# A change to a kernel

A Trainium2 kernel in raw Bass. Each change is traced through the code before it is run; then its result is given, and at the end why.

## The inputs

From the reference program:

~~~python
kernel_name = 'mk_vit_tower_cls_d1_tok_img1024_r4_1d1ebd'
~~~

The reference program's inputs, by name, type and shape:

~~~text
x: float32 [32, 256, 256, 1]
cls_tok: float32 [1, 1, 256]
L0_tok_Wa: float32 [1024, 1]
L0_tok_ba: float32 [1]
L0_tok_Wd1: float32 [3072, 3]
L0_tok_bd1: float32 [3]
L0_tok_Wd2: float32 [12288, 3]
L0_tok_bd2: float32 [3]
L0_tok_Wd3: float32 [49152, 3]
L0_tok_bd3: float32 [3]
L0_attn_w_qkv: float32 [256, 16, 192]
L0_attn_b_qkv: float32 [16, 192]
L0_attn_w_out: float32 [16, 64, 256]
L0_attn_b_out: float32 [256]
L0_ffn_w_gate: float32 [1024, 256]
L0_ffn_w_up: float32 [1024, 256]
L0_ffn_w_down: float32 [256, 1024]
~~~

## The kernel

This version passes the check below. Parts that the changes do not touch are left out, as marked.

~~~python
from contextlib import ExitStack
import concourse.bass as bass
from concourse import mybir
ALU = mybir.AluOpType
ACT = mybir.ActivationFunctionType
AX = mybir.AxisListType
F32 = mybir.dt.float32
F16 = mybir.dt.float16
P = 128
IMAGES, SIDE = 32, 256
HEADS, DH = 16, 64
INNER = 1024
T = SIDE // P
KC = SIDE // P
PAIRS = HEADS // 2
CLS = P
KW = SIDE + 1
W0 = P + 1
SCOLS = W0 + KW
WSCALE = 64.0
MAGIC = 1.5 * 2.0 ** 23
# ... lines 22 to 44 stand in the diff
    def settle(self):
        self.eng.wait_ge(self.sem, self.base + self.n)
    def link(self, ins):
        self.mark(ins)
        self.settle()
def pt_use(h, start):
# ... lines 51 to 53 left out
def vit_layer(nc, x, cls_tok, Wa, ba, Wd1, bd1, Wd2, bd2, Wd3, bd3, w_qkv, b_qkv, w_out, b_out,
              w_gate, w_up, w_down, c_cos, c_sin, c_rel, c_mask, c_row, c_avg, c_eye, out):
    with ExitStack() as ctx:
# ... lines 57 to 62 left out
        bias = sb("bias", [P, HEADS, 2 * W0])
        avg = sb("avg", [P, 3, P])
        eye = sb("eye", [P, P])
        eye16 = sb("eye16", [P, P], F16)
        ones = sb("ones", [P, P])
# ... lines 68 to 73 left out
        wgu = sb("wgu", [P, KC, 2 * INNER], F16)
# ... lines 75 to 79 left out
        g1 = sb("g1", [P, 3, T * 2 * 128])
        g2 = sb("g2", [P, 3, T * 2 * 64])
        g3 = sb("g3", [P, 4, T * 2 * 32])
        gbias = sb("gbias", [P, 10])
        fac = sb("fac", [P, 9])
        negh = sb("negh", [P, 1])
        magic = sb("magic", [P, 1])
        wsc = sb("wsc", [P, 16])
        xin = sb("xin", [P, T, SIDE])
        d1 = sb("d1", [P, T, 2, 128])
        d2 = sb("d2", [P, T, 2, 64])
        d3 = sb("d3", [P, T, 2, 32])
        part = sb("part", [P, 10])
        vtmp = sb("vtmp", [P, 768])
        zz = sb("zz", [P, 10])
# ... lines 95 to 103 left out
        ve = sb("ve", [P, T])
        rstd = sb("rstd", [P, T])
        xn = sb("xn", [P, T, SIDE])
        dots = u0[:, :, :].rearrange("p t n -> p (t n)")
# ... lines 108 to 124 left out
        ve2 = sb("ve2", [P, T])
        rstd2 = sb("rstd2", [P, T])
        xq = sb("xq", [P, T, SIDE], F16)
        xqt = sb("xqt", [P, KC, SIDE], F16)
        es = sb("es", [P, 24])
        th = sb("th", [P, 2, 512])
        xn2 = th[:, 0, :].rearrange("p (t n) -> p t n", t=T)
        q2 = sb("q2", [P, INNER], F16)
# ... lines 133 to 147 left out
        gu = carve(INNER)
# ... lines 149 to 168 left out
        psum = [ctx.enter_context(nc.psum_tensor(f"bank{i}", [P, 512], F32)) for i in range(8)]
        s_bank, pt_bank, o_bank, b_bank, g_bank, u_bank = psum[0:2], psum[2:4], psum[4], psum[5], psum[6], psum[7]
# ... lines 171 to 177 left out
        x_in, d_ready, sum_ready = sem("x_in"), sem("d_ready"), sem("sum_ready")
        z_ready, ez_ready, u_ready, syn_ready = sem("z_ready"), sem("ez_ready"), sem("u_ready"), sem("syn_ready")
        var_ready, rstd_ready, h_ready, hr_ready = sem("var_ready"), sem("rstd_ready"), sem("h_ready"), sem("hr_ready")
        hr_moved, xn_ready, chain_a = sem("hr_moved"), sem("xn_ready"), sem("chain_a")
        xt_ready, xth_done, xtl_done = sem("xt_ready"), sem("xth_done"), sem("xtl_done")
        qk_ready, rq_ready, t1_done, t2_ready, qk_done = sem("qk_ready"), sem("rq_ready"), sem("t1_done"), sem("t2_ready"), sem("qk_done")
        rot_done = [sem("rot_done0"), sem("rot_done1")]
        v_ready, vf_ready, vh_done, vl_done = sem("v_ready"), sem("vf_ready"), sem("vh_done"), sem("vl_done")
        s_ready, t_done, e_done, pt_ready = sem("s_ready"), sem("t_done"), sem("e_done"), sem("pt_ready")
        hi_done, pt_free, pv_done, ao_ready, rinv_ready = sem("hi_done"), sem("pt_free"), sem("pv_done"), sem("ao_ready"), sem("rinv_ready")
        op_ready, h2_done, var2_ready, rstd2_ready = sem("op_ready"), sem("h2_done"), sem("var2_ready"), sem("rstd2_ready")
        xq_ready, xqt_ready, xqt_done, coeffs = sem("xq_ready"), sem("xqt_ready"), sem("xqt_done"), sem("coeffs")
        g_ready, up_ready, th_done, gate_done, gu_done = sem("g_ready"), sem("up_ready"), sem("th_done"), sem("gate_done"), sem("gu_done")
        s2_ready, round_done, q2_ready, q2t_ready, q2t_done = sem("s2_ready"), sem("round_done"), sem("q2_ready"), sem("q2t_ready"), sem("q2t_done")
# ... lines 192 to 201 left out
            step(31, 1)
            step(32, 0)
            step(33, 1)
        def stages(s):
            if not isinstance(s, int):
                return True, True, True, True
# ... lines 208 to 213 stand in the diff
            return isinstance(i, int) and i == 0
        def rope_parts(par, g):
            if g < 4:
                return [(qt[par][:, 2 * g:2 * g + 2, :], slice(0, SIDE))]
            j = slice(2 * g - 8, 2 * g - 6)
            return [(kt[par][:, j, 0:P], slice(0, P)), (kt[par][:, j, P + 1:KW], slice(P, SIDE))]
        def weight_parts(wqk, wv, k):
            n = HEADS * DH
            for dst, q in ((wqk[:, k, 0:n], 0), (wqk[:, k, n:2 * n], 1), (wv[:, k, :], 2)):
                yield dst.rearrange("p (h d) -> p h d", h=HEADS), q
        block = ctx.enter_context(nc.Block())
        @block.sync
        def _(sp):
# ... lines 227 to 230 left out
            sp.dma_start(clsb, cls_tok[0, 0:1, :].broadcast_to([P, SIDE])).then_inc(const_in, 16)
            sp.dma_start(bo_row, b_out.unsqueeze(0)).then_inc(const_in, 16)
            for k, b in enumerate((bd1, bd2, bd3)):
                sp.dma_start(gbias[:, 3 * k:3 * k + 3], b.unsqueeze(0).broadcast_to([P, 3])).then_inc(const_in, 16)
            sp.dma_start(gbias[:, 9:10], ba.unsqueeze(0).broadcast_to([P, 1])).then_inc(const_in, 16)
# ... lines 236 to 249 left out
            sp.dma_start(rawd.rearrange("p (m n) -> p m n", n=INNER), w_down.rearrange("(m p) n -> p m n", p=P)).then_inc(ff_in, 16)
# ... lines 251 to 256 left out
            def rotate(b, g):
                sp.wait_ge(rq_ready, 8 * b + g + 1)
                fence(sp)
                if g >= 2 or not isinstance(b, int) or b > 0:
                    sp.wait_ge(qk_done, 8 * b + g - 1)
# ... lines 262 to 265 left out
            def step(s, par):
                has_a, has_b, has_c, has_e = stages(s)
                for k in range(SLOTS):
                    if k == 0 and has_c:
# ... lines 270 to 274 left out
                        sp.dma_start(hr2[:, 1 - par, :], hr[:, 1 - par, :]).then_inc(hr_moved, 16)
                    if k == 1 and (not isinstance(s, int) or s + 2 < IMAGES):
                        sp.wait_ge(d_ready, s + 2)
# ... lines 278 to 294 left out
        def _(pool):
            pool.memset(ones[:, :], 1.0).then_inc(fill_done, 1)
            pool.memset(negh[:, :], -0.5).then_inc(fill_done, 1)
            pool.memset(magic[:, :], MAGIC).then_inc(fill_done, 1)
            for l in range(3):
                pool.memset(fac[:, 3 * l:3 * l + 3], (0.125, 0.25, 0.5)[l]).then_inc(fill_done, 1)
            pool.memset(g3[:, 3, :], 0.0).then_inc(fill_done, 1)
            pool.wait_ge(fill_done, 2)
            pool.wait_ge(cls_var, 1)
            pool.tensor_tensor(rstd[:, 0:1], ve[:, 0:1], negh[:, :], ALU.pow).then_inc(cls_rstd, 1)
            pool.wait_ge(prep_done, 1)
            def coefficients(a):
                pool.wait_ge(x_in, 16 * (a + 1))
                if not isinstance(a, int) or a > 0:
                    pool.wait_ge(u_ready, a)
                pool.tensor_tensor(d1[:, :, 0, :], xin[:, :, 0::2], xin[:, :, 1::2], ALU.add).then_inc(coeffs, 1)
                pool.tensor_tensor(d1[:, :, 1, :], xin[:, :, 0::2], xin[:, :, 1::2], ALU.subtract).then_inc(coeffs, 1)
                pool.wait_ge(coeffs, 4 * a + 2)
                pool.tensor_tensor(d2[:, :, 0, :], d1[:, :, 0, 0::2], d1[:, :, 0, 1::2], ALU.add).then_inc(coeffs, 1)
                pool.tensor_tensor(d2[:, :, 1, :], d1[:, :, 0, 0::2], d1[:, :, 0, 1::2], ALU.subtract).then_inc(coeffs, 1)
                pool.wait_ge(coeffs, 4 * a + 4)
                pool.tensor_tensor(d3[:, :, 0, :], d2[:, :, 0, 0::2], d2[:, :, 0, 1::2], ALU.add)
                pool.tensor_tensor(d3[:, :, 1, :], d2[:, :, 0, 0::2], d2[:, :, 0, 1::2], ALU.subtract).then_inc(d_ready, 1)
# ... lines 318 to 323 stand in the diff
                        g = QK_SLOT.index(k - 1)
                        pool.wait_ge(rot_done[g % 2], 256 * s + 64 * (g // 2 + 1))
                        r = rot[:, g % 2]
                        pool.tensor_tensor(r, r, sin[:, :].unsqueeze(1).broadcast_to([P, 2, SIDE]), ALU.mult).then_inc(t2_ready, 1)
                        pool.wait_ge(t1_done, 8 * s + g + 1)
                        pool.wait_ge(t2_ready, 8 * s + g + 1)
                        for dst, cols in rope_parts(par, g):
                            ins = pool.tensor_tensor(dst, dst, rot[:, g % 2, :, cols], ALU.add)
                        ins.then_inc(qk_done, 1)
                    if has_b and k in V_SLOT:
                        v = V_SLOT.index(k)
                        t, n = v // 2, v % 2
# ... lines 336 to 347 stand in the diff
                        obb = ob[:, :].unsqueeze(1).broadcast_to([P, T, SIDE])
                        pool.wait_ge(h_ready, s + 2)
                        pool.tensor_tensor(hr[:, 1 - par, :].rearrange("p (t n) -> p t n", t=T), hh[:, :, :], obb, ALU.add).then_inc(hr_ready, 1)
            coefficients(0)
            each_step(pool, step)
        @block.scalar
        def _(act):
            def identity(dst, src, **kw):
                return act.activation(dst, src, ACT.Identity, **kw)
            def exps(c, h):
                r = tp[:, h % 4]
                for t in range(T):
                    act.wait_ge(t_done, 32 * c + 2 * h + t + 1)
                    cols = r[:, 0:W0] if t == 0 else r[:, W0:SCOLS]
                    act.activation(cols, cols, ACT.Exp, bias=nm[:, t, h:h + 1], scale=-1.0,
                                   accum_out=rs[:, t, h:h + 1]).then_inc(e_done, 1)
# ... lines 364 to 372 left out
                if not first(c):
                    act.wait_ge(op_ready, c)
                hi_of(c, at_use(g, last), at_h[:, :, 2 * g:2 * g + 2, :],
                      pt_bank[at_use(g, last) % 2][:, :].rearrange("p (t j n) -> p t j n", t=T, j=2))
            def step(s, par):
                has_a, has_b, has_c, has_e = stages(s)
# ... lines 379 to 386 stand in the diff
                        act.activation(q2t[:, :, :].rearrange("p j n -> p (j n)"), g_bank[:, :].bitcast(F16), ACT.Copy).then_inc(q2t_done, 1)
# ... lines 388 to 393 stand in the diff
                    if has_b and k in QK_SLOT:
                        g = QK_SLOT.index(k)
                        act.wait_ge(qk_ready, 8 * s + g + 1)
                        if g >= 2 or not isinstance(s, int) or s > 0:
                            act.wait_ge(t1_done, 8 * s + g - 1)
                            act.wait_ge(rot_done[g % 2], 256 * s + 64 * (g // 2))
                        q_scale = 1.0 / WSCALE / (3 * DH) ** 0.5 if g < 4 else 1.0 / WSCALE
                        identity(rq[:, g % 2, 0], b_bank[:, 0:SIDE], bias=bqk[:, 2 * g:2 * g + 1], scale=q_scale)
                        ins = identity(rq[:, g % 2, 1], b_bank[:, SIDE:512], bias=bqk[:, 2 * g + 1:2 * g + 2], scale=q_scale)
                        ins.then_inc(rq_ready, 1)
                    if has_a and k == SUM_SLOT + 1:
                        act.wait_ge(z_ready, s + 2)
                        act.activation(ez[:, :], zz[:, :], ACT.Exp).then_inc(ez_ready, 1)
                    if has_c:
                        pt_hi(c, k, start)
                    if k == 2 and has_e and not start:
# ... lines 410 to 427 stand in the diff
                        if n >= 2 or not start:
                            act.wait_ge(gu_done, 4 * e + n - 1)
                        act.activation(th[:, n % 2], g_bank[:, :], ACT.Tanh, scale=es[:, 6 + n // 2:7 + n // 2]).then_inc(th_done, 1)
            act.preload_act_table(ACT.Exp)
            act.wait_ge(wq_in, 16 * 9)
            for k in range(KC):
                for dst, q in weight_parts(wqk_h, wv_h, k):
                    act.activation(dst, raw[:, k, :, q * DH:(q + 1) * DH], ACT.Copy, scale=WSCALE).then_inc(w_hi, 1)
            act.activation(wo_h[:, :, :], rawo, ACT.Copy, scale=WSCALE).then_inc(w_hi, 1)
            for u in range(6):
                act.wait_ge(turned, u + 1)
                src = psum[u % 2][:, :].bitcast(F16)
                if u < 4:
                    ins = act.activation(wgu[:, u % 2, (u // 2) * INNER:(u // 2 + 1) * INNER], src, ACT.Copy)
# ... lines 442 to 447 left out
        def _(pe):
# ... lines 449 to 455 left out
            for lvl, (w, n) in enumerate(((rd3, 128), (rd2, 64), (rd1, 32))):
                plus, minus = row[2 * lvl], row[2 * lvl + 1]
                for t in range(T):
                    rows = slice(t * P, (t + 1) * P)
                    for lohi in range(2):
# ... lines 461 to 463 left out
                        bank = psum[u % 8][:, 0:3 * n]
# ... lines 465 to 480 left out
            pe.matmul(psum[1][:, 0:3], ones[:, :], wsc[:, 0:3], start=True, stop=True).then_inc(cls_turned, 1)
# ... lines 482 to 496 left out
            pe.matmul(psum[6][:, 0:SIDE], ones[0:1, :], bo_row, start=False, stop=True).then_inc(ob_ready, 1)
            pe.wait_ge(mean_ready, 1)
            for w in range(3):
                pe.wait_ge(tern_ready, w + 1)
                for k in range(2):
# ... lines 502 to 504 left out
                    bank = psum[u % 2][:, :].bitcast(F16)
# ... lines 506 to 515 left out
            def scores(c, h, par, start):
                half = slice(64 * (h % 2), 64 * (h % 2) + 64)
                if not start or h >= 2:
                    pe.wait_ge(t_done, 32 * c + 2 * h - 2)
                j = h // 2
                bank = s_bank[h % 2]
                pe.matmul(bank[:, 0:W0], qt[par][half, j, 0:P], kt[par][half, j, 0:W0], start=True, stop=True)
                pe.matmul(bank[:, W0:SCOLS], qt[par][half, j, P:SIDE], kt[par][half, j, :], start=True, stop=True).then_inc(s_ready, 1)
# ... lines 524 to 542 left out
            def values(c, h, par, start):
# ... lines 544 to 548 left out
                feat = slice(h * DH, (h + 1) * DH)
                for t in range(T):
                    dst = o_bank[:, t * SIDE + (h % 4) * DH:t * SIDE + (h % 4 + 1) * DH]
                    blocks = [(0, 0)] if t == 0 else [(1, 0), (2, 1)]
                    for n, (pb, kb) in enumerate(blocks):
                        ins = split3(dst, (ptr_h[:, h % 2, pb, :], ptr_l[:, h % 2, pb, :]),
                                     (vh[par][:, kb, feat], vl[par][:, kb, feat]), n == 0, n == len(blocks) - 1)
                ins.then_inc(pv_done, 1)
            def step(s, par):
                has_a, has_b, has_c, has_e = stages(s)
                start = isinstance(s, int) and s == 1
                a, c, e, cp = s + 1, s - 1, s - 1, 1 - par
                for k in range(SLOTS):
# ... lines 562 to 576 stand in the diff
                        pe.wait_ge(xq_ready, e + 1)
                        for kc in range(KC):
                            for t in range(T):
# ... lines 580 to 592 stand in the diff
                            pe.wait_ge(vf_ready, 4 * s)
                        for kc in range(KC):
                            for t in range(T):
                                ins = pe.transpose(b_bank[:, kc * SIDE + t * P:kc * SIDE + (t + 1) * P], xn[:, t, kc * P:(kc + 1) * P], eye[:, :])
                        ins.then_inc(xt_ready, 1)
                    if has_b and k in QK_SLOT:
# ... lines 599 to 604 stand in the diff
                            chunk = slice((2 * g + i) * P, (2 * g + i + 1) * P)
                            for kc in range(KC):
                                ins = split3(b_bank[:, i * SIDE:(i + 1) * SIDE], (wqk_h[:, kc, chunk], wqk_l[:, kc, chunk]),
                                             (xt_h[:, kc, :], xt_l[:, kc, :]), kc == 0, kc == KC - 1)
# ... lines 609 to 617 stand in the diff
                        else:
                            pe.wait_ge(vf_ready, 4 * s + v)
                        t, cols = v // 2, slice((v % 2) * 512, (v % 2 + 1) * 512)
                        for kc in range(KC):
                            ins = split3(b_bank[:, :], (xt_h[:, kc, t * P:(t + 1) * P], xt_l[:, kc, t * P:(t + 1) * P]),
                                         (wv_h[:, kc, cols], wv_l[:, kc, cols]), kc == 0, kc == KC - 1)
# ... lines 624 to 630 stand in the diff
                        pe.matmul(b_bank[:, :], avg[:, 2, :], u3[:, :, :].rearrange("p t n -> p (t n)").unsqueeze(2).broadcast_to([P, T * 64, 4]), start=False, stop=True).then_inc(syn_ready, 1)
                    if has_c:
                        transposes(c, k, start)
                    if k == 2 and has_e and not start:
                        out_transposes(c - 1, 3, not has_c)
                    if has_c and k >= 6 and k % 4 == 2:
                        out_transposes(c, k // 4 - 1)
                    if has_e and k in OP_SLOT and not start:
                        t = OP_SLOT.index(k)
                        if t == 0:
                            pe.wait_ge(q2t_done, 2 * e)
                            pe.wait_ge(pt_free, 20 * (e - 1) + at_use(3, not has_c) + 1)
                        for j in range(PAIRS):
                            ins = split3(g_bank[:, t * SIDE:(t + 1) * SIDE], (at_h[:, t, j, :], at_l[:, t, j, :]),
# ... lines 645 to 663 stand in the diff
                            pe.wait_ge(gu_done, 4 * e + 4)
                        else:
                            pe.wait_ge(vf_ready, 4 * s + 2 if has_b else 4 * IMAGES)
                        pe.wait_ge(q2t_done, 2 * e + t + 1)
                        for j in range(INNER // P):
                            ins = pe.matmul((b_bank, u_bank)[t][:, 0:SIDE], q2t[:, j, :], wdn[:, j, :], start=j == 0, stop=j == INNER // P - 1)
                        ins.then_inc(down_ready, 1)
                    if has_c and k >= 1:
# ... lines 672 to 677 stand in the diff
            ts, tt, stt = dve.tensor_scalar, dve.tensor_tensor, dve.scalar_tensor_tensor
            prep_chain = Chain(dve, prep, 0)
            link, mark = prep_chain.link, prep_chain.mark
            dve.wait_ge(const_in, 16 * 15)
            link(dve.bn_stats(st[:, 0, :], clsb))
            link(dve.bn_aggr(mv[:, 0, :], st[:, 0, :]))
            ts(ve[:, 0:1], mv[:, 0, 1:2], 1e-5, None, ALU.add).then_inc(cls_var, 1)
            mark(dve.tensor_copy(eye16[:, :], eye[:, :]))
            for h in range(HEADS):
                slope = 2.0 ** (-0.5 * (h + 1)) * 8.0
                mark(stt(bias[:, h, :], rel, slope, mask, ALU.mult, ALU.add))
            dve.wait_ge(cls_rstd, 1)
            ts(xn2[:, 0, :], clsb, mv[:, 0, 0:1], rstd[:, 0:1], ALU.subtract, ALU.mult).then_inc(cls_normed, 1)
            for u in range(14):
                dve.wait_ge(spread_ready, u + 1)
                lvl, t, lohi = (u // 4, u // 2 % 2, u % 2) if u < 12 else (3, u - 12, 0)
                if lvl < 3:
                    n = 128 >> lvl
                    dst = (g1, g2, g3)[lvl][:, 0:3, :].rearrange("p o (t l c) -> p o t l c", t=T, l=2)[:, :, t, lohi, :]
# ... lines 697 to 703 left out
            for k, w in enumerate((rawg, rawu, rawd)):
                dve.tensor_reduce(wsc[:, k:k + 1], w, AX.X, ALU.add, apply_absolute_value=True).then_inc(abs_ready, 1)
            dve.wait_ge(cls_turned, 1)
            dve.tensor_copy(rot[:, 0, 0, :], psum[0][:, 0:KC * P]).then_inc(xct_ready, 1)
# ... lines 708 to 728 left out
            tt(vcls, psum[5][:, 0:PAIRS], bv[:, :], ALU.add).then_inc(vcls_ready, 1)
            link(ts(bqk[:, 0:PAIRS], bqk[:, 0:PAIRS], (3 * DH) ** -0.5, None, ALU.mult))
            for k, w in enumerate((rawg, rawu, rawd)):
# ... lines 732 to 735 left out
                ts(tern, w, -MAGIC, None, ALU.add).then_inc(tern_ready, 1)
# ... lines 737 to 743 left out
            dve.tensor_copy(gs[:, 40:41], magic[:, :]).then_inc(prep_done, 1)
            dve.wait_ge(prep_done, 1)
            ca, ce = Chain(dve, chain_a, CHAIN_A), Chain(dve, chain_e, CHAIN_E)
            def ttr(c, h, start):
                dve.wait_ge(s_ready, 16 * c + h + 1)
                if not start or h >= 4:
                    dve.wait_ge(pt_ready, 20 * c + pt_use(h - 4, start) + 1 if h >= 4 else 20 * c - 20 + pt_use(h + 12, False) + 1)
                fence(dve)
                r, bank = tp[:, h % 4], s_bank[h % 2]
                for t in range(T):
                    cols = slice(0, W0) if t == 0 else slice(W0, SCOLS)
                    b = bias[:, h, W0:2 * W0] if t == 0 else bias[:, h, 0:KW]
                    dve.tensor_tensor_reduce(r[:, cols], bank[:, cols], b, -1.0, 3.0e38, ALU.add, ALU.min,
                                             nm[:, t, h:h + 1]).then_inc(t_done, 1)
            def lo_of(c, use, dst, src, hi):
                dve.wait_ge(hi_done, 20 * c + use + 1)
                tt(dst, src, hi, ALU.subtract).then_inc(pt_free, 1)
# ... lines 761 to 763 left out
            def at_lo(c, g, last=False):
                feat = slice(2 * g, 2 * g + 2)
                lo_of(c, at_use(g, last), at_l[:, :, feat, :], pt_bank[at_use(g, last) % 2][:, :].rearrange("p (t j n) -> p t j n", t=T, j=2), at_h[:, :, feat, :])
            def normalise(c, g):
                dve.wait_ge(e_done, 32 * c + 8 * g + 8)
                dve.reciprocal(rinv[:, :, :], rs[:, :, 4 * g:4 * g + 4]).then_inc(rinv_ready, 1)
                dve.wait_ge(rinv_ready, 4 * c + g + 1)
                dve.wait_ge(pv_done, 16 * c + 4 * g + 4)
                if not first(c) or g >= 2:
# ... lines 773 to 781 stand in the diff
                           gs[:, 0:3].unsqueeze(2).broadcast_to([P, 3, 3]), ALU.subtract))
                ts(zz[:, 9:10], zz[:, 9:10], -1.0, None, ALU.mult).then_inc(z_ready, 1)
            def gate_scalars(a):
                dve.wait_ge(ez_ready, a + 1)
                ca.mark(dve.tensor_reduce(gs[:, 4:7], ez[:, 0:9].rearrange("p (l o) -> p l o", l=3), AX.X, ALU.add))
                ca.link(ts(gs[:, 7:8], ez[:, 9:10], 1.0, None, ALU.add))
                ca.link(dve.reciprocal(gs[:, 8:12], gs[:, 4:8]))
                fw = gs[:, 12:21]
                ca.link(tt(fw.rearrange("p (l o) -> p l o", l=3), ez[:, 0:9].rearrange("p (l o) -> p l o", l=3),
                           gs[:, 8:11].unsqueeze(2).broadcast_to([P, 3, 3]), ALU.mult))
                ca.link(tt(fw, fw, fac[:, :], ALU.mult))
                ca.mark(ts(gs[:, 21:24], gs[:, 14:21:3], -1.0, None, ALU.mult))
                ca.mark(tt(gs[:, 24:27], gs[:, 13:21:3], gs[:, 14:21:3], ALU.subtract))
                ca.mark(tt(gs[:, 27:30], gs[:, 14:21:3], gs[:, 13:21:3], ALU.subtract))
                ca.link(stt(gs[:, 30:31], gs[:, 11:12], 0.125, gs[:, 12:13], ALU.mult, ALU.subtract))
# ... lines 797 to 815 left out
            def combine_high(a):
# ... lines 817 to 824 left out
                stt(u1[:, :, 1::2], hi1, sc(29), w1, ALU.mult, ALU.add).then_inc(u_ready, 1)
            def norm_stats(chain, src, stats, agg, shifted, ready, index):
# ... lines 827 to 833 left out
                ts(shifted[:, :], agg[:, :, 1], 1e-5, None, ALU.add).then_inc(ready, 1)
            def quantise_tokens(e, ep):
                dve.wait_ge(rstd2_ready, e + 1)
# ... lines 837 to 839 left out
                ce.link(dve.tensor_reduce(es[:, 0:2], xn2[:, :, :], AX.X, ALU.max, apply_absolute_value=True))
                ce.link(ts(es[:, 0:2], es[:, 0:2], 1e-5, None, ALU.max))
                ce.link(dve.reciprocal(es[:, 2:4], es[:, 0:2]))
                ce.mark(ts(es[:, 4:6], es[:, 2:4], 127.0, None, ALU.mult))
                ce.mark(ts(es[:, 6:8], es[:, 0:2], wsc[:, 9:10], None, ALU.mult))
                ce.link(ts(es[:, 8:10], es[:, 0:2], wsc[:, 10:11], None, ALU.mult))
                ce.mark(tt(es[:, 10:12], es[:, 6:8], es[:, 8:10], ALU.mult))
            def round_tokens(e):
                ce.settle()
                for t in range(T):
                    ce.mark(ts(xn2[:, t, :], xn2[:, t, :], es[:, 4 + t:5 + t], MAGIC, ALU.mult, ALU.add))
                ce.settle()
                ts(xq[:, :, :], xn2[:, :, :], -MAGIC, None, ALU.add).then_inc(xq_ready, 1)
            def inner_scale(e, t):
                f = es[:, 10 + t:11 + t]
                ce.link(dve.tensor_reduce(es[:, 12 + t:13 + t], gu, AX.X, ALU.max, apply_absolute_value=True))
                ce.link(ts(es[:, 12 + t:13 + t], es[:, 12 + t:13 + t], f, 1e-5, ALU.mult, ALU.max))
                ce.link(dve.reciprocal(es[:, 14 + t:15 + t], es[:, 12 + t:13 + t]))
                ce.mark(ts(es[:, 20 + t:21 + t], es[:, 12 + t:13 + t], wsc[:, 11:12], None, ALU.mult))
                ts(es[:, 18 + t:19 + t], es[:, 14 + t:15 + t], f, 127.0, ALU.mult, ALU.mult).then_inc(s2_ready, 1)
            def step(s, par):
# ... lines 861 to 873 stand in the diff
                        stt(h2[:, ep, t, :], (b_bank, u_bank)[t][:, 0:SIDE], es[:, 20 + t:21 + t], h2[:, ep, t, :], ALU.mult, ALU.add).then_inc(out_ready, 1)
                        dve.wait_ge(out_ready, 2 * e + t + 1)
                        assert t == 0 or ce.n == CHAIN_E, ce.n
                    if has_e and not start and k == 1:
                        normalise(c - 1, 3)
                    if has_c and k >= 5 and k % 4 == 1:
                        normalise(c, k // 4 - 1)
                    if has_b and k == XT_SLOT:
                        dve.wait_ge(xth_done, s + 1)
                        tt(xt_l[:, :, :], b_bank[:, :].rearrange("p (k n) -> p k n", k=KC), xt_h[:, :, :], ALU.subtract).then_inc(xtl_done, 1)
                    if has_b and k in QK_SLOT:
                        g = QK_SLOT.index(k)
                        dve.wait_ge(rq_ready, 8 * s + g + 1)
                        for n, (dst, r) in enumerate(rope_parts(par, g)):
                            ins = tt(dst, rq[:, g % 2, :, r], cos[:, r].unsqueeze(1).broadcast_to([P, 2, r.stop - r.start]), ALU.mult)
                        ins.then_inc(t1_done, 1)
                    if has_b and k in V_SLOT:
                        v = V_SLOT.index(k)
                        t, cols = v // 2, slice((v % 2) * 512, (v % 2 + 1) * 512)
                        dve.wait_ge(v_ready, 4 * s + v + 1)
# ... lines 894 to 909 stand in the diff
                        gate_scalars(a)
                    if has_a and k == SUM_SLOT + 2:
                        combine_low(a)
                    if has_a and k == SUM_SLOT + 3:
                        combine_high(a)
                    if has_a and k == SYN_SLOT:
# ... lines 916 to 918 left out
                        tt(hh[:, :, :], b_bank[:, :].rearrange("p (t n) -> p t n", t=T), u0[:, :, :], ALU.add).then_inc(h_ready, 1)
                        dve.wait_ge(h_ready, a + 1)
                        norm_stats(ca, hh, st, mv, ve, var_ready, a)
                    if has_a and k == SYN_SLOT + 2:
                        dve.wait_ge(rstd_ready, a + 1)
                        for t in range(T):
                            ins = ts(xn[:, t, :], hh[:, t, :], mv[:, t, 0:1], rstd[:, t:t + 1], ALU.subtract, ALU.mult)
                        ins.then_inc(xn_ready, 1)
                        assert ca.n == CHAIN_A, ca.n
                    if has_c:
                        pt_lo(c, k, start)
                    if k == 2 and has_e and not start:
# ... lines 931 to 933 left out
                    if has_e and k == OP_SLOT[1]:
# ... lines 935 to 942 left out
                        else:
                            dve.wait_ge(op_ready, e)
                            dve.wait_ge(hr_moved, 16 * e)
                            stt(dst, g_bank[:, :].rearrange("p (t n) -> p t n", t=T), 1.0 / WSCALE,
                                hr2[:, par, :].rearrange("p (t n) -> p t n", t=T), ALU.mult, ALU.add).then_inc(h2_done, 1)
                            dve.wait_ge(h2_done, e + 1)
                        norm_stats(ce, dst, st2, mv2, ve2, var2_ready, e)
                    if has_e and k == XQ_SLOT:
                        quantise_tokens(e, ep)
                    if has_e and k == XQ_SLOT + 1:
                        round_tokens(e)
                    if has_e and k in Q2_SLOT:
                        t = Q2_SLOT.index(k)
                        dve.wait_ge(round_done, 2 * e + t + 1)
                        if not start or t == 1:
                            dve.wait_ge(q2t_ready, 2 * e + t)
                        ts(q2[:, :], gu, -MAGIC, None, ALU.add).then_inc(q2_ready, 1)
                    if has_e and k in GU_SLOT:
                        n = GU_SLOT.index(k)
                        t, cols = n // 2, slice((n % 2) * 512, (n % 2 + 1) * 512)
                        dve.wait_ge(th_done, 4 * e + n + 1)
                        dve.wait_ge(up_ready, 4 * e + n + 1)
                        stt(th[:, n % 2], th[:, n % 2], 1.0, g_bank[:, :], ALU.add, ALU.mult).then_inc(gate_done, 1)
                        dve.wait_ge(gate_done, 4 * e + n + 1)
                        tt(gu[:, cols], u_bank[:, :], th[:, n % 2], ALU.mult).then_inc(gu_done, 1)
# ... lines 968 to 973 stand in the diff
        'L0_ffn_w_down']
def shape_tables():
    import numpy as np
    freq = (1.0 / 10000.0 ** (np.arange(0, DH, 2, dtype=np.float32) / np.float32(DH))).astype(np.float32)
    angle = np.outer(freq, np.arange(1, SIDE + 1, dtype=np.float32)).astype(np.float32)
# ... lines 979 to 986 left out
    for lvl in range(3):
        block = 2 << lvl
        for r in range(SIDE):
            rows[r // block, 2 * lvl, r] = 1.0 / block
            rows[r // block, 2 * lvl + 1, r] = (1.0 if r % block < block // 2 else -1.0) / block
# ... lines 992 to 1012 left out
~~~

## The check

Each version is built for the chip and then run in the instruction-level simulator with its race detector on. The run must end, and the outputs must be finite and agree with the reference within bounds. A version can fail by a data race, a semaphore race, a deadlock, NaN or inf, wrong values, a read of memory that it has not written, or a refusal by the build. The simulator fills memory that was never written with NaN and refuses most reads of bytes that still belong to an earlier tile.

## Change 1, to the kernel above

~~~diff
--- before.py
+++ after.py
@@ -22,23 +22,26 @@
 SLOTS = 16
 QK_GROUPS = 8
 XT_SLOT = 0
-QK_SLOT = [1, 2, 3, 4, 5, 6, 7, 8]
+QK_SLOT = [1, 2, 3, 4, 5, 7, 8, 9]
 COEFF_SLOT = 12
-DOT_SLOT = {0: slice(0, 3), 1: slice(3, 6), 2: slice(6, 10)}
-SUM_SLOT, SYN_SLOT = 4, 9
+DOT_SLOT = {13: slice(0, 3), 14: slice(3, 6), 15: slice(6, 10)}
+SUM_SLOT, SYN_SLOT = 1, 6
 V_SLOT = [10, 11, 13, 14]
+BEFORE_SYN = sum(k < SYN_SLOT for k in QK_SLOT)
+AHEAD = 2
+SUM_BANK = (SUM_SLOT + AHEAD) % 2
 SUM_COLS = slice(400, 410)
 OP_SLOT = [3, 4]
 XQ_SLOT, XQT_SLOT = 5, 7
 GU_SLOT = [7, 8, 10, 11]
-Q2_SLOT = [9, 12]
-Q2T_SLOT, DOWN_SLOT = [10, 13], [12, 14]
+Q2_SLOT = [9, 13]
+Q2T_SLOT, DOWN_SLOT = [9, 13], [12, 14]
 CHAIN_A, CHAIN_E = 38, 23
 class Chain:
     def __init__(self, eng, sem, per_stage):
         self.eng, self.sem, self.per, self.base, self.n = eng, sem, per_stage, 0, 0
-    def begin(self, index):
-        self.base, self.n = index * self.per, 0
+    def begin(self, index, n=0):
+        self.base, self.n = index * self.per, n
     def mark(self, ins):
         ins.then_inc(self.sem, 1)
         self.n += 1
@@ -208,6 +211,10 @@
             return s + 1 < IMAGES, 0 <= s < IMAGES, 1 <= s <= IMAGES, 1 <= s
         def next_c(s):
             return not isinstance(s, int) or 0 <= s < IMAGES
+        def head_ahead(s, k):
+            if k + AHEAD < HEADS:
+                return (s - 1, k + AHEAD, isinstance(s, int) and s == 1) if stages(s)[2] else None
+            return (s, k + AHEAD - HEADS, isinstance(s, int) and s == 0) if next_c(s) else None
         def fence(eng):
             eng.sem_inc(fences, 1)
         def first(i):
@@ -318,6 +325,12 @@
             def step(s, par):
                 has_a, has_b, has_c, has_e = stages(s)
                 for k in range(SLOTS):
+                    if has_e and k == XQ_SLOT:
+                        pool.wait_ge(var2_ready, s)
+                        pool.tensor_tensor(rstd2[:, :], ve2[:, :], negh[:, :].broadcast_to([P, T]), ALU.pow).then_inc(rstd2_ready, 1)
+                    if has_a and k == SYN_SLOT + 1:
+                        pool.wait_ge(var_ready, s + 2)
+                        pool.tensor_tensor(rstd[:, :], ve[:, :], negh[:, :].broadcast_to([P, T]), ALU.pow).then_inc(rstd_ready, 1)
                     if k == COEFF_SLOT and (not isinstance(s, int) or s + 2 < IMAGES):
                         coefficients(s + 2)
                     if has_b and k - 1 in QK_SLOT:
@@ -336,12 +349,6 @@
                         pool.wait_ge(vh_done, 4 * s + v + 1)
                         cols = slice(n * 512, (n + 1) * 512)
                         pool.tensor_tensor(vl[par][:, t, cols], vf[:, :], vh[par][:, t, cols], ALU.subtract).then_inc(vl_done, 1)
-                    if has_e and k == XQ_SLOT - 1:
-                        pool.wait_ge(var2_ready, s)
-                        pool.tensor_tensor(rstd2[:, :], ve2[:, :], negh[:, :].broadcast_to([P, T]), ALU.pow).then_inc(rstd2_ready, 1)
-                    if has_a and k == SYN_SLOT + 1:
-                        pool.wait_ge(var_ready, s + 2)
-                        pool.tensor_tensor(rstd[:, :], ve[:, :], negh[:, :].broadcast_to([P, T]), ALU.pow).then_inc(rstd_ready, 1)
                     if has_a and k == SYN_SLOT + 2:
                         if not isinstance(s, int) or s >= 1:
                             pool.wait_ge(hr_moved, 16 * s)
@@ -379,8 +386,8 @@
                 start = isinstance(s, int) and s == 1
                 c, e = s - 1, s - 1
                 for k in range(SLOTS):
-                    if has_e and k in Q2T_SLOT:
-                        t = Q2T_SLOT.index(k)
+                    if has_e and k - 1 in Q2T_SLOT:
+                        t = Q2T_SLOT.index(k - 1)
                         act.wait_ge(q2t_ready, 2 * e + t + 1)
                         if not start or t == 1:
                             act.wait_ge(down_ready, 2 * e + t)
@@ -388,6 +395,10 @@
                     if has_e and k == XQT_SLOT:
                         act.wait_ge(xqt_ready, e + 1)
                         act.activation(xqt[:, :, :].rearrange("p k n -> p (k n)"), u_bank[:, 0:SIDE].bitcast(F16), ACT.Copy).then_inc(xqt_done, 1)
+                    if has_e and k in Q2_SLOT:
+                        t = Q2_SLOT.index(k)
+                        act.wait_ge(s2_ready, 2 * e + t + 1)
+                        identity(gu, gu, bias=magic[:, 0:1], scale=es[:, 18 + t:19 + t]).then_inc(round_done, 1)
                     if has_b and k == XT_SLOT:
                         act.wait_ge(xt_ready, s + 1)
                         act.activation(xt_h[:, :, :], b_bank[:, :].rearrange("p (k n) -> p k n", k=KC), ACT.Copy).then_inc(xth_done, 1)
@@ -410,18 +421,13 @@
                         at_hi(c - 1, 3, not has_c)
                     if has_c and k >= 6 and k % 4 == 2:
                         at_hi(c, k // 4 - 1)
-                    if has_c and k + 1 < HEADS:
-                        exps(c, k + 1)
-                    if next_c(s) and k + 1 == HEADS:
-                        exps(c + 1, 0)
+                    ahead = head_ahead(s, k)
+                    if ahead:
+                        exps(*ahead[:2])
                     if has_b and k in V_SLOT:
                         v = V_SLOT.index(k)
                         act.wait_ge(vf_ready, 4 * s + v + 1)
                         act.activation(vh[par][:, v // 2, (v % 2) * 512:(v % 2 + 1) * 512], vf[:, :], ACT.Copy).then_inc(vh_done, 1)
-                    if has_e and k in Q2_SLOT:
-                        t = Q2_SLOT.index(k)
-                        act.wait_ge(s2_ready, 2 * e + t + 1)
-                        identity(gu, gu, bias=magic[:, 0:1], scale=es[:, 18 + t:19 + t]).then_inc(round_done, 1)
                     if has_e and k in GU_SLOT:
                         n = GU_SLOT.index(k)
                         act.wait_ge(g_ready, 4 * e + n + 1)
@@ -562,15 +568,15 @@
                     if has_a and k == SUM_SLOT:
                         pe.wait_ge(chain_a, CHAIN_A * a + 10)
                         if has_c:
-                            pe.wait_ge(t_done, 32 * c + 2 * k)
-                        pe.matmul(s_bank[(SUM_SLOT + 1) % 2][:, SUM_COLS], ones[:, :], part[:, :], start=True, stop=True).then_inc(sum_ready, 1)
+                            pe.wait_ge(t_done, 32 * c + 2 * k + 2)
+                        pe.matmul(s_bank[SUM_BANK][:, SUM_COLS], ones[:, :], part[:, :], start=True, stop=True).then_inc(sum_ready, 1)
                     if has_a and k == SUM_SLOT + 2:
                         pe.wait_ge(chain_a, CHAIN_A * a + 11)
-                    if has_c and k + 1 < HEADS:
-                        scores(c, k + 1, cp, start)
-                    if next_c(s) and k + 1 == HEADS:
-                        pe.wait_ge(qk_done, 8 * s + 8)
-                        scores(c + 1, 0, par, isinstance(s, int) and s == 0)
+                    ahead = head_ahead(s, k)
+                    if ahead:
+                        if ahead[1] == 0:
+                            pe.wait_ge(qk_done, 8 * s + 8)
+                        scores(ahead[0], ahead[1], par if ahead[1] < AHEAD else cp, ahead[2])
                     if has_e and k == XQT_SLOT:
                         if not start:
                             pe.wait_ge(out_ready, 2 * e)
@@ -580,13 +586,6 @@
                                 at = kc * SIDE + t * P
                                 ins = pe.transpose(u_bank[:, :].bitcast(F16)[:, at:at + P], xq[:, t, kc * P:(kc + 1) * P], eye16[:, :])
                         ins.then_inc(xqt_ready, 1)
-                    if has_e and k in Q2T_SLOT:
-                        t = Q2T_SLOT.index(k)
-                        pe.wait_ge(gate_done, 4 * e + 2 * t + 2)
-                        pe.wait_ge(q2_ready, 2 * e + t + 1)
-                        for j in range(INNER // P):
-                            ins = pe.transpose(g_bank[:, :].bitcast(F16)[:, j * P:(j + 1) * P], q2[:, j * P:(j + 1) * P], eye16[:, :])
-                        ins.then_inc(q2t_ready, 1)
                     if has_b and k == XT_SLOT:
                         pe.wait_ge(xn_ready, s + 1)
                         if not isinstance(s, int) or s > 0:
@@ -599,6 +598,8 @@
                         g = QK_SLOT.index(k)
                         if g == 0:
                             pe.wait_ge(xtl_done, s + 1)
+                        elif g == BEFORE_SYN and has_a:
+                            pe.wait_ge(h_ready, a + 1)
                         else:
                             pe.wait_ge(rq_ready, 8 * s + g)
                         for i in range(2):
@@ -609,9 +610,7 @@
                         ins.then_inc(qk_ready, 1)
                     if has_b and k in V_SLOT:
                         v = V_SLOT.index(k)
-                        if v == 0 and has_a:
-                            pe.wait_ge(h_ready, a + 1)
-                        elif v == 0:
+                        if v == 0:
                             pe.wait_ge(rq_ready, 8 * s + 8)
                         elif v == 2 and has_e:
                             pe.wait_ge(out_ready, 2 * e + 1)
@@ -624,7 +623,7 @@
                         ins.then_inc(v_ready, 1)
                     if has_a and k == SYN_SLOT:
                         if has_b:
-                            pe.wait_ge(rq_ready, 8 * s + 8)
+                            pe.wait_ge(rq_ready, 8 * s + BEFORE_SYN)
                         pe.wait_ge(u_ready, a + 1)
                         pe.matmul(b_bank[:, :], avg[:, 0, :], u1[:, :, :].rearrange("p t n -> p (t n)"), start=True, stop=False)
                         pe.matmul(b_bank[:, :], avg[:, 1, :], u2[:, :, :].rearrange("p t n -> p (t n)").unsqueeze(2).broadcast_to([P, T * 128, 2]), start=False, stop=False)
@@ -645,19 +644,6 @@
                                          (wo_h[:, j, :], wo_l[:, j, :]), j == 0, j == PAIRS - 1)
                         if t == 1:
                             ins.then_inc(op_ready, 1)
-                    if has_e and k in GU_SLOT:
-                        n = GU_SLOT.index(k)
-                        t, half = n // 2, n % 2
-                        pe.wait_ge(xqt_done, e + 1)
-                        for bank, read, ready, base in ((g_bank, gate_done, g_ready, 0), (u_bank, gu_done, up_ready, INNER)):
-                            if n >= 1:
-                                pe.wait_ge(read, 4 * e + n)
-                            if n == 2 and bank is g_bank:
-                                pe.wait_ge(q2t_done, 2 * e + 1)
-                            for kc in range(KC):
-                                ins = pe.matmul(bank[:, :], xqt[:, kc, t * P:(t + 1) * P],
-                                                wgu[:, kc, base + half * 512:base + (half + 1) * 512], start=kc == 0, stop=kc == KC - 1)
-                            ins.then_inc(ready, 1)
                     if has_e and k in DOWN_SLOT:
                         t = DOWN_SLOT.index(k)
                         if t == 1:
@@ -672,6 +658,26 @@
                         values(c, k - 1, cp, start)
                     if has_e and not start and k == 0:
                         values(c - 1, HEADS - 1, par, False)
+                    if has_e and k in GU_SLOT:
+                        n = GU_SLOT.index(k)
+                        t, half = n // 2, n % 2
+                        pe.wait_ge(xqt_done, e + 1)
+                        for bank, read, ready, base in ((g_bank, gate_done, g_ready, 0), (u_bank, gu_done, up_ready, INNER)):
+                            if n >= 1:
+                                pe.wait_ge(read, 4 * e + n)
+                            if n == 2 and bank is g_bank:
+                                pe.wait_ge(q2t_done, 2 * e + 1)
+                            for kc in range(KC):
+                                ins = pe.matmul(bank[:, :], xqt[:, kc, t * P:(t + 1) * P],
+                                                wgu[:, kc, base + half * 512:base + (half + 1) * 512], start=kc == 0, stop=kc == KC - 1)
+                            ins.then_inc(ready, 1)
+                    if has_e and k in Q2T_SLOT:
+                        t = Q2T_SLOT.index(k)
+                        pe.wait_ge(gate_done, 4 * e + 2 * t + 2)
+                        pe.wait_ge(q2_ready, 2 * e + t + 1)
+                        for j in range(INNER // P):
+                            ins = pe.transpose(g_bank[:, :].bitcast(F16)[:, j * P:(j + 1) * P], q2[:, j * P:(j + 1) * P], eye16[:, :])
+                        ins.then_inc(q2t_ready, 1)
             each_step(pe, step)
         @block.vector
         def _(dve):
@@ -773,9 +779,19 @@
                     dve.wait_ge(pt_ready, 20 * c + at_use(g - 2) + 1 if g >= 2 else 20 * c - 20 + at_use(g + 2) + 1)
                 tt(ao[:, g % 2].rearrange("p t (h d) -> p t h d", h=4), o_bank[:, :].rearrange("p (t h d) -> p t h d", t=T, h=4),
                    rinv[:, :, :].unsqueeze(3).broadcast_to([P, T, 4, DH]), ALU.mult).then_inc(ao_ready, 1)
+            def dot_products(a, which):
+                if which.start == 0:
+                    ca.begin(a)
+                    dve.wait_ge(d_ready, a + 1)
+                for lvl, o in ((0, 0), (0, 1), (0, 2), (0, 3), (1, 0), (1, 1), (1, 2), (2, 0), (2, 1), (2, 2))[which]:
+                    g, d = ((g3, d3), (g2, d2), (g1, d1))[lvl]
+                    n = (128, 256, 512)[lvl]
+                    col = 9 if (lvl, o) == (0, 3) else 3 * lvl + o
+                    ca.link(dve.tensor_tensor_reduce(dots[:, 0:n], d[:, :, :, :].rearrange("p t l n -> p (t l n)"), g[:, o, :],
+                                                     1.0, 0.0, ALU.mult, ALU.add, part[:, col:col + 1]))
             def gates(a):
                 dve.wait_ge(sum_ready, a + 1)
-                ins = tt(zz[:, :], s_bank[(SUM_SLOT + 1) % 2][:, SUM_COLS], gbias[:, :], ALU.add)
+                ins = tt(zz[:, :], s_bank[SUM_BANK][:, SUM_COLS], gbias[:, :], ALU.add)
                 ca.link(ins)
                 ca.link(dve.tensor_reduce(gs[:, 0:3], zz[:, 0:9].rearrange("p (l o) -> p l o", l=3), AX.X, ALU.max))
                 ca.mark(tt(zz[:, 0:9].rearrange("p (l o) -> p l o", l=3), zz[:, 0:9].rearrange("p (l o) -> p l o", l=3),
@@ -861,13 +877,12 @@
                 has_a, has_b, has_c, has_e = stages(s)
                 start = isinstance(s, int) and s == 1
                 a, c, e, ep = s + 1, s - 1, s - 1, 1 - par
-                ca.begin(a)
+                ca.begin(a, 10)
                 ce.begin(e)
                 for k in range(SLOTS):
-                    if has_c and k + 1 < HEADS:
-                        ttr(c, k + 1, start)
-                    if next_c(s) and k + 1 == HEADS:
-                        ttr(c + 1, 0, isinstance(s, int) and s == 0)
+                    ahead = head_ahead(s, k)
+                    if ahead:
+                        ttr(*ahead)
                     if has_e and k - 1 in DOWN_SLOT:
                         t = DOWN_SLOT.index(k - 1)
                         dve.wait_ge(down_ready, 2 * e + t + 1)
@@ -894,16 +909,8 @@
                         if v > 0 or not isinstance(s, int) or s > 0:
                             dve.wait_ge(vl_done, 4 * s + v)
                         stt(vf[:, :], b_bank[:, :], 1.0 / WSCALE, vb[:, cols], ALU.mult, ALU.subtract).then_inc(vf_ready, 1)
-                    if has_a and k in DOT_SLOT:
-                        if k == 0:
-                            dve.wait_ge(d_ready, a + 1)
-                        for lvl, o in ((0, 0), (0, 1), (0, 2), (0, 3), (1, 0), (1, 1), (1, 2), (2, 0), (2, 1), (2, 2))[DOT_SLOT[k]]:
-                            g, d = ((g3, d3), (g2, d2), (g1, d1))[lvl]
-                            n = (128, 256, 512)[lvl]
-                            col = 9 if (lvl, o) == (0, 3) else 3 * lvl + o
-                            ca.mark(dve.tensor_tensor_reduce(dots[:, 0:n], d[:, :, :, :].rearrange("p t l n -> p (t l n)"), g[:, o, :],
-                                                             1.0, 0.0, ALU.mult, ALU.add, part[:, col:col + 1]))
-                            ca.settle()
+                    if k in DOT_SLOT and (not isinstance(s, int) or s + 2 < IMAGES):
+                        dot_products(s + 2, DOT_SLOT[k])
                     if has_a and k == SUM_SLOT:
                         gates(a)
                     if has_a and k == SUM_SLOT + 1:
@@ -968,6 +975,7 @@
                         dve.wait_ge(gu_done, 4 * e + n + 1)
                         if n % 2 == 1:
                             inner_scale(e, t)
+            dot_products(0, slice(0, 10))
             each_step(dve, step)
 _INS = ['x', 'cls_tok', 'L0_tok_Wa', 'L0_tok_ba', 'L0_tok_Wd1', 'L0_tok_bd1', 'L0_tok_Wd2', 'L0_tok_bd2', 'L0_tok_Wd3',
         'L0_tok_bd3', 'L0_attn_w_qkv', 'L0_attn_b_qkv', 'L0_attn_w_out', 'L0_attn_b_out', 'L0_ffn_w_gate', 'L0_ffn_w_up',
~~~

### Trace

1. The hunks in order.
- Constants: QK_SLOT, DOT_SLOT 13-15, SUM_SLOT 1, SYN_SLOT 6, Q2_SLOT and Q2T_SLOT 9/13. New names are BEFORE_SYN = 5, AHEAD = 2, SUM_BANK = (1+2)%2 = 1. `Chain.begin` gains n.
- `head_ahead`: the (image, head, start) of the scores two slots ahead.
- Pool: both `pow` instructions (rstd2, rstd) move to the slot top.
- ACT: the q2t copy goes to Q2T+1, the gu rounding moves earlier, exps use `head_ahead`.
- PE: sum matmul wait and bank, scores, b_bank waits at QK/V/SYN; GU and Q2T blocks go to the end of the slot.
- DVE: `dot_products`, gates bank, `ca.begin(a, 10)`, ttr, and an initial dot call.

2. Which heads run where? At s=0, k=14 and 15 give (0,0,True) and (0,1,True). At s=1, k=0..13 give (0,2..15,True), then (1,0,False) and (1,1,False). At s=31, k=14 gives (31,0). At s=32, heads 2..15 of image 31 run and k=14 returns None; s=33 returns None throughout. Each head occurs once, on all three engines. Q/K parity: heads 0 and 1 take `par`, later ones `cp`, which one step later is the same buffer. `qk_done` 8*s+8 is awaited at head 0, and head 1 follows on PE. That closes.

3. Are s_bank reuse and tp reuse still guarded? `pe.wait_ge(t_done, 32 * c + 2 * h - 2)`: for h=5 it is 32c+8, so heads 0..3 are reduced, and bank 1's last user, head 3, is out. For head 0 of image s it is 32s-2, through head 14 of the previous image; head 1 needs 32s. For tp, ttr(c,h) waits for the transpose of head h-4, which PE issues at slot h-4, while ttr runs at h-2. Head 0 at slot 14 needs head 12, transposed at slot 12. No cycle. nm and rs columns for heads 0 and 1 are rewritten at 14/15, after normalise(c,0) at slot 5, whose reciprocal is awaited through `rinv_ready`.

4. Can the sum share bank 1 with a score or a DVE read? At slot 1 PE waits t_done 32c+4, so heads 0 and 1 are read; then it writes columns 400:410, then scores(c,3) writes columns 0:386 on the same queue. The `start=True` of the scores clears bits, not the finished sum data. DVE runs ttr(c,3), then gates. The next bank 1 write is scores(c,5) at slot 3. PE stands there at `chain_a, CHAIN_A * a + 11`, which is the gates read, since the ten dots take 1..10. The Trainium skill's PSUM page reports a collision when two engines access one bank and quadrant together; this wait keeps PE off the bank. At s=0 the same wait precedes head 1.

5. Does the chain count survive the dots moving a step ahead? The initial call gives chain_a 1..10. Step -1 starts with base 0, n=10 and reaches 38 at slot 6; the assertion stands at slot 8. Slot 13 calls `ca.begin(1)`, base 38, and the dots reach 48; step 0 sets base 38, n=10. A dynamic s=2 ends its own work at 38*4=152, then its dots use base 152, and s=3 uses base 152, n=10. s=29 prepares image 31; s=30 prepares none; s=30 is the last has_a. Counts agree.

6. What do the earlier dots overwrite? `dots` is u0. For image s+2 it is written at slots 13-15 of step s; u0's reader, the hh add at slot 6, is awaited through `h_ready`. `part` is read by the sum matmul at slot 1, awaited in gates by `sum_ready`. d1-d3 come from pool slot 12 under `d_ready` a+1 = s+3; pool had waited u_ready s+2, after combine_high at slot 4. xin for s+2 is requested at SP slot 1 with d_ready s+2, already met by the previous slot 12. At step -1, slot 13, d_ready 2 needs u_ready 1 from slot 4. No circle.

7. b_bank order on PE: XT 0, QK 1-5, SYN 6, QK 7-9, V 10/11, DOWN 12, V 13/14. SYN waits rq_ready 8s+5, all five groups evacuated. Group 5 waits h_ready a+1, after DVE has read SYN; with no has_a at s=31 it takes rq_ready 8s+5. V0 waits rq_ready 8s+8. DOWN 0 waits vf_ready 4s+2, V2 waits out_ready 2e+1, the next XT waits vf_ready 4s. Every writer has its reader's count.

8. The g_bank round trip. GU n=1 ends slot 8; inner_scale gives s2_ready 2e+1. At slot 9 ACT rounds first, DVE makes q2, and PE at the end waits gate_done 4e+2 and q2_ready 2e+1, then transposes. ACT copies at the top of slot 10; PE's GU n=2, at the end of slot 10, waits q2t_done 2e+1, gate_done 4e+2 and gu_done 4e+2. Second trip: rounding and transposes at 13, ACT copy at the top of 14 with down_ready 2e+1 from slot 12, DOWN 1 at 14 on q2t_done 2e+2. Could PE at the end of 13 starve DVE? DVE needs V2 and transposes(13), both issued earlier in that slot. No.

9. The pools and small chains. Pool at the top of slot 5 waits var2_ready from DVE's end of slot 4; quantise at slot 5 waits rstd2. Pool at 7 waits var_ready from DVE slot 6, and xn at slot 8 waits rstd. The gates chain at 1, ez at 2, gate_scalars at 2, combine at 3 and 4, SYN at 6 run forward. At slot 7, XQT needs xq_ready from DVE slot 6, and PE slot 7 needs xqt_done only at its end. xn at slot 8 is written after image s's XT read, known to DVE through xth_done.

10. The residual path: the printed hr_moved 16*s wait still precedes pool's hr write, now at slot 8. `if k == 0 and has_c:` puts the move at slot 0; the SP waits before it are left out, and the wait counts (16*s on pool, 16*e on DVE) fit a move early in the step.

11. Weighing. No fault was met. The riskiest new access is the sum in bank 1 between heads 1, 3 and 5, closed by t_done `32 * c + 2 * k + 2` and by chain_a +11. Next is dots over u0, closed by `h_ready`. Arithmetic is unchanged, so values should hold. The forecast is a pass, with residual doubt in left-out lines.

Verdict before the run: it passes the check (chance of passing: 85 in 100).

### Result

The version passed the check.

## Why change 1 passed

A near version deadlocked:

~~~text
DeadlockException: Deadlock detected!
simulate(): machine quiescent with 7 timeline(s) still parked — deadlock:
  Core 0: ACT waits for PE, PE waits for ACT.
  The program has branches, so an instruction said to be still to come may never run.
  Core 0: ACT is stuck at I-1249 (EventSemaphore, just before kernel.py:362): qk_ready (Sem141) is 5 and must be >= 6. PE I-3105 (Matmult, kernel.py:456) would add 1, but comes 15 instructions after I-3089, where PE is stuck; 42 more instructions would add to it.
[cut]
~~~

From that version to this one:

~~~diff
--- before.py
+++ after.py
@@ -28,4 +28,5 @@
 SUM_SLOT, SYN_SLOT = 1, 6
 V_SLOT = [10, 11, 13, 14]
+BEFORE_SYN = sum(k < SYN_SLOT for k in QK_SLOT)
 AHEAD = 2
 SUM_BANK = (SUM_SLOT + AHEAD) % 2
@@ -598,4 +599,6 @@
                         if g == 0:
                             pe.wait_ge(xtl_done, s + 1)
+                        elif g == BEFORE_SYN and has_a:
+                            pe.wait_ge(h_ready, a + 1)
                         else:
                             pe.wait_ge(rq_ready, 8 * s + g)
@@ -608,7 +611,5 @@
                     if has_b and k in V_SLOT:
                         v = V_SLOT.index(k)
-                        if v == 0 and has_a:
-                            pe.wait_ge(h_ready, a + 1)
-                        elif v == 0:
+                        if v == 0:
                             pe.wait_ge(rq_ready, 8 * s + 8)
                         elif v == 2 and has_e:
@@ -623,5 +624,5 @@
                     if has_a and k == SYN_SLOT:
                         if has_b:
-                            pe.wait_ge(rq_ready, 8 * s + 8)
+                            pe.wait_ge(rq_ready, 8 * s + BEFORE_SYN)
                         pe.wait_ge(u_ready, a + 1)
                         pe.matmul(b_bank[:, :], avg[:, 0, :], u1[:, :, :].rearrange("p t n -> p (t n)"), start=True, stop=False)
~~~

The easiest place to break is `b_bank` at the moved SYN slot. With `SYN_SLOT` at 6, only the groups in slots 1 to 5 precede it, so `BEFORE_SYN` is 5. PE's queue must not wait for a count that its own later matmuls enable. The line `pe.wait_ge(rq_ready, 8 * s + BEFORE_SYN)` asks only for evacuations of groups already issued.

The near version asked for `8 * s + 8`. Its message shows ACT stuck on `qk_ready`: 5, needing 6, with PE I-3105 due to add it 15 instructions past the stuck I-3089. That is s = 0: five groups done, and the sixth sits behind SYN. PE's own wait is cut from the message; likely it is this one, and the counts fit. The rule, that a wait cannot need an increment from behind itself on the same queue, comes from the code and the message.

Lowering the count alone would leave group 5 writing `b_bank` on `rq_ready` 8s+5, already met, while DVE may still read the synthesis. `elif g == BEFORE_SYN and has_a:` with `h_ready` a+1 closes that, and V0 then waits `rq_ready` 8s+8 for the last QK group. That half-change was not run.

On a chip. No chip run of this version is shown, and a pass in the simulator leaves that open.

The trace in hindsight. The forecast was right. Step 7 decided it: SYN waits for five groups, group 5 for `h_ready`, V0 for all eight, so neither the near version's cycle nor an overwrite of `b_bank` remains. Steps 4 and 5 also recount: columns 0:386 against 400:410, and bases 38 and 152. Step 10 rested on left-out SP lines for the waits before the `hr` move, and step 5 assumed which steps run in the left-out loop; the pass settles both for the simulator only.

To carry over. When a slot that shares a PSUM bank moves in among another block's slots, recount its wait to the groups already issued on that queue, and move the reader's wait to the first writer after it.
